# A change to a kernel

A Trainium2 kernel in raw Bass. Each change is traced through the code before it is run; then its result is given, and at the end why.

## The inputs

From the reference program:

~~~python
kernel_name = 'mk_xattn_ffn_d1_seqx_r8_a387e3'
~~~

The reference program's inputs, by name, type and shape:

~~~text
x: float32 [4, 512, 128]
ctx_1024: float32 [4, 154, 128]
L0_xattn_qkv_w: float32 [384, 128]
L0_xattn_qkv_b: float32 [384]
L0_xattn_sa_out_w: float32 [128, 128]
L0_xattn_sa_out_b: float32 [128]
L0_xattn_in_proj_w: float32 [384, 128]
L0_xattn_in_proj_b: float32 [384]
L0_xattn_mha_out_w: float32 [128, 128]
L0_xattn_mha_out_b: float32 [128]
L0_xattn_lin1_w: float32 [512, 128]
L0_xattn_lin1_b: float32 [512]
L0_xattn_lin2_w: float32 [128, 512]
L0_xattn_lin2_b: float32 [128]
L0_xattn_ln1_g: float32 [128]
L0_xattn_ln1_b: float32 [128]
L0_xattn_ln2_g: float32 [128]
L0_xattn_ln2_b: float32 [128]
L0_xattn_ln3_g: float32 [128]
L0_xattn_ln3_b: float32 [128]
L0_ffn_router_w: float32 [128, 8]
L0_ffn_router_b: float32 [8]
L0_ffn_w1: float32 [8, 128, 512]
L0_ffn_b1: float32 [8, 512]
L0_ffn_gate: float32 [8, 512]
L0_ffn_w2: float32 [8, 512, 128]
L0_ffn_b2: float32 [8, 128]
L0_ffn_sw1: float32 [128, 256]
L0_ffn_sb1: float32 [256]
L0_ffn_sgate: float32 [256]
L0_ffn_sw2: float32 [256, 128]
L0_ffn_sb2: float32 [128]
L0_ffn_shared_weight: float32 []
L0_ffn_ln_g: float32 [128]
L0_ffn_ln_b: float32 [128]
~~~

## The kernel

This version passes the check below. Parts that the changes do not touch are left out, as marked.

~~~python
from contextlib import ExitStack
import concourse.bass as bass
from concourse import mybir
ALU = mybir.AluOpType
ACT = mybir.ActivationFunctionType
AX = mybir.AxisListType
F32 = mybir.dt.float32
F32R = mybir.dt.float32r
U32 = mybir.dt.uint32
I32 = mybir.dt.int32
P = 128
EPS = 1e-5
DVE_STEPS = 138
COMB_STEPS = 30
PREP_STEPS = 12
class Chain:
    def __init__(self, eng, sem, per=0, turn=0, done=0):
        self.eng, self.sem, self.per, self.turn, self.done, self.n = eng, sem, per, turn, done, 0
    def step(self, instruction):
        instruction.then_inc(self.sem, 1)
        self.n += 1
    def settle(self):
        self.eng.wait_ge(self.sem, self.turn * self.per + self.done + self.n)
    def link(self, instruction):
        self.step(instruction)
        self.settle()
# ... lines 27 to 31 left out
):
    B, S, D = x.shape
    M = ctx_1024.shape[1]
    E, _, F = w1.shape
    FF = lin1_w.shape[0]
    FS = sw1.shape[1]
    H = 8
    DH = D // H
    TB = S // P
    NT = B * TB
    MT = M - P
    HG = 4
    Q = P // HG
    MP = P + Q
    FC = F // P
    FFC = FF // P
    FSC = FS // P
    K2 = 2
    TOKENS = NT * P
    REG = TOKENS + P
    TILES = 40
    ROW = 132
    W_COL, I_COL = D, D + 1
    U = 2
    RU = 4
    assert D == P and S % P == 0 and B % U == 0 and TILES % RU == 0 and H * DH == P
    assert TILES >= K2 * NT + E - 1 and DH < Q and MT <= Q
    C_B1 = 0
    C_B2 = C_B1 + E * F
    C_SB2 = C_B2 + E * D
    C_BR = C_SB2 + D
    C_L2 = C_BR + E
    C_MO = C_L2 + D
    C_QK = C_MO + D
    C_END = C_QK + 2 * D
    IDLE = TILES - K2 * NT
    assert NT == IDLE + E
    rows = nc.dram_tensor("dispatched_rows", [E * REG + IDLE * P, ROW], F32).ap()
    pads = nc.dram_tensor("padding_rows", [E * P, ROW], F32).ap()
    results = nc.dram_tensor("expert_results", [K2 * TOKENS + NT * P, D], F32).ap()
    with ExitStack() as ctx:
        def sb(name, shape, dt=F32):
            return ctx.enter_context(nc.sbuf_tensor(name, shape, dt))
        def sem(name):
            return ctx.enter_context(nc.semaphore(name))
        def sides(name):
            return [sem(f"{name}{u}") for u in range(U)]
        def pair(name, shape, dt=F32):
            return [sb(f"{name}{u}", shape, dt) for u in range(U)]
        SL = TB * P
        GS = HG + 1
        pT = pair("pT", [P, GS, SL])
# ... lines 84 to 86 left out
            def __init__(self, ap):
                self.ap, self.at = ap, 0
            def cut(self, n, p=P):
                self.at += n
                assert self.at <= self.ap.shape[1]
                return self.ap[0:p, self.at - n:self.at]
# ... lines 93 to 98 left out
        wl1 = early.cut(FFC * D).rearrange("p (k c) -> p k c", k=FFC)
        wl2 = early.cut(FF)
        early = Space(flat[1])
        ctx_main = early.cut(B * D).rearrange("p (b c) -> p b c", b=B)
        ctx_tail = early.cut(B * D, MT).rearrange("p (b c) -> p b c", b=B)
        sel0 = early.cut(H * P).rearrange("p (h c) -> p h c", h=H)
        w1g = sb("w1g", [P, E * F])
        w2s = sb("w2s", [P, E * F])
        GH = 2
        gate_bc = sb("gate_bc", [P, GH * F])
        sw1s = sb("sw1s", [P, FS])
        sw2s = sb("sw2s", [P, FSC, D])
        wr = sb("wr", [P, E])
        T_SAO, T_Q, T_K, T_V, T_MO, T_L1, T_L2 = 0, 1, 2, 3, 4, 5, 5 + FFC
        NTR = T_L2 + FFC
# ... lines 114 to 125 left out
        col_sbg = sb("col_sbg", [P, FSC])
        col_sw = sb("col_sw", [P, 1])
        sig = sb("sig", [P, 1])
        qkvb = sb("qkvb", [P, 3])
        BC = ("sab", "vb2", "g1", "b1", "g2", "b2", "g3", "b3", "g4", "b4")
        bc = {name: sb("bc_" + name, [P, D]) for name in BC}
        N1, N2 = E * F // P, E * D // P
        NV = N1 + N2 + 5
        bcol = sb("bcol", [P, NV])
        gcol = sb("gcol", [P, N1])
        bcol_hi = sb("bcol_hi", [P, NV], F32R)
        bcol_lo = sb("bcol_lo", [P, NV], F32R)
        br_row = sb("br_row", [2, E])
        br_hi = sb("br_hi", [2, E], F32R)
        mrow = sb("mrow", [2, 1])
        brow = sb("brow", [P, C_END], F32R)
        ident = sb("ident", [P, P])
        before = sb("before", [P, P])
        onef = sb("onef", [P, P])
        one2 = sb("one2", [P, P], F32R)
# ... lines 146 to 165 left out
        h0b = pair("h0b", [P, TB, D])
# ... lines 167 to 180 left out
        x1, x2 = h0, h0b
        assert 2 * HG == H
        flat3 = lambda ap: ap.rearrange("p t d -> p (t d)")
        av = [[flat3(h0b[u][:, :, :]), flat3(y[u][:, :, :])] for u in range(U)]
        junk = pair("junk", [P, D])
        xt = [kb[0][:, k * ROW:(k + 1) * ROW] for k in range(RU)]
        yt = [h0b[0][:, k, :] for k in range(RU)]
        hx = [pT[u][:, 0] for u in range(U)]
        hxT = [pT[u][:, 1] for u in range(U)]
        hs = [pT[u][:, 0:FSC] for u in range(U)]
        xtT = [actT[u][:, 0:P] for u in range(U)]
        late = Space(flat[0][:, 2 * SL:])
        lgm, pr, oh0, oh1, key, picks, tot, incl, slot, cmp, tmp = [late.cut(NT * E) for _ in range(11)]
        late = Space(flat[1][:, 2 * SL:])
        tcmp = late.cut(TILES * E).rearrange("p (j e) -> p j e", j=TILES)
# ... lines 196 to 203 left out
        meta = sb("meta", [P, 2, TILES], I32)
# ... lines 205 to 208 left out
        quad = [ctx.enter_context(nc.psum_tensor(f"quad{u}", [P, 4, 512], F32)) for u in range(U)]
        bank = [[quad[u][:, k, :] for k in range(4)] for u in range(U)]
        in_x, in_w, in_ctx, in_late = sem("in_x"), sem("in_w"), sem("in_ctx"), sem("in_late")
        in_vec, in_col = sem("in_vec"), sem("in_col")
        in_w1, in_w2, in_gate, gate_used = sem("in_w1"), sem("in_w2"), sem("in_gate"), sem("gate_used")
# ... lines 214 to 216 left out
        mm_pr, mm_sb, bcol_set, brow_set = sem("mm_pr"), sem("mm_sb"), sem("bcol_set"), sem("brow_set")
# ... lines 218 to 230 left out
        lg_ps, lg_set = sides("lg_ps"), sides("lg_set")
        max0_set, ex_set, picks_set, rank_ps = sem("max0_set"), sem("ex_set"), sem("picks_set"), sem("rank_ps")
        dve_rout, slots_set, meta_set = sem("dve_rout"), sem("slots_set"), sem("meta_set")
        rows_out, pads_out, pads_set = sem("rows_out"), sem("pads_out"), sem("pads_set")
        hs_ps, hs_set, sh_ps, sh_set = sides("hs_ps"), sides("hs_set"), sides("sh_ps"), sides("sh_set")
        xt_in, y_set, y_out = ([sem(f"{s}{k}") for k in range(RU)] for s in ("xt_in", "y_set", "y_out"))
        xt_ps, xt_sb, up_ps, h_set = sides("xt_ps"), sides("xt_sb"), sides("up_ps"), sides("h_set")
        hT_ps, hT_sb, dn_ps, y_up = sides("hT_ps"), sides("hT_sb"), sides("dn_ps"), sides("y_up")
        yk_in, fin_set, fin_out = sides("yk_in"), sides("fin_set"), sides("fin_out")
        cv_var, cv_rstd = sides("cv_var"), sides("cv_rstd")
        TURNS = B // U
        ETURNS = TILES // RU
        PT = RU // U
        N_COL = 14
        SEGS = (C_SB2, C_L2, C_MO, C_QK, C_QK + D)
        x_v = x.rearrange("b (t p) d -> p (b t) d", p=P)
        out_v = out.rearrange("b (t p) d -> p (b t) d", p=P)
        res_v = results.rearrange("(t p) d -> p t d", p=P)
        def column(v):
            return v.rearrange("(c p) -> p c", p=P)
        def apart(eng):
            eng.sem_inc(unread, 1)
        block = ctx.enter_context(nc.Block())
        @block.sync
        def _(sp):
# ... lines 256 to 273 left out
            sp.wait_ge(bcol_set, 2)
            sp.wait_ge(pool_consts, 1)
            for r, part in enumerate((bcol_hi, bcol_lo)):
                def put(at, n, cols):
                    sp.dma_start(brow[r:r + 1, at:at + n].bitcast(F32), cols.bitcast(F32)).then_inc(brow_set, 16)
                for k, at in enumerate(SEGS):
                    put(at, D, part[:, N1 + N2 + k:N1 + N2 + k + 1])
                put(C_B1, E * F, part[:, 0:N1])
                put(C_B2, E * D, part[:, N1:N1 + N2])
            for e in range(E):
                sp.dma_start(w1g[:, e * F:(e + 1) * F], w1[e]).then_inc(in_w1, 16)
            for g in range(E // GH):
                if g:
                    sp.wait_ge(gate_used, g)
                sp.dma_start(gate_bc[:, :], gate[g * GH:(g + 1) * GH, :].rearrange("e f -> (e f)")
                             .partition_broadcast(P)).then_inc(in_gate, 16)
            for e in range(E):
                sp.dma_start(w2s[:, e * F:(e + 1) * F].rearrange("p (c d) -> p c d", d=D),
                             w2[e].rearrange("(c p) d -> p c d", p=P)).then_inc(in_w2, 16)
            sp.wait_ge(meta_set, 1)
            for e in range(E):
                n = sp.value_load(cnti[0:1, e:e + 1], min_val=0, max_val=TOKENS)
                sp.dma_start(rows[bass.ds(n + e * REG, P), :], pads[e * P:(e + 1) * P, :]).then_inc(pads_out, 16)
            sp.wait_ge(pads_out, 16 * (E + 2))
            sp.wait_ge(rows_out, 16 * K2 * NT)
            def load_tile(j, k):
                at = sp.value_load(meta[0:1, 1, bass.ds(j, 1)], min_val=0, max_val=E * REG + (IDLE - 1) * P)
                sp.dma_start(xt[k], rows[bass.ds(at, P), :]).then_inc(xt_in[k], 16)
            for k in range(RU):
                load_tile(k, k)
            with sp.Fori(0, ETURNS - 1) as it:
                for k in range(RU):
                    sp.wait_ge(y_out[k], (it + 1) * 16)
                    load_tile((it + 1) * RU + k, k)
            for k in range(RU):
                sp.wait_ge(y_out[k], 16 * ETURNS)
            def load_results(b, u):
                for k in range(K2):
                    sp.dma_start(yk[k][u], res_v[:, bass.ds(b * TB + k * NT, TB), :]).then_inc(yk_in[u], 16)
            def store(b, u):
                sp.dma_start(out_v[:, bass.ds(b * TB, TB), :], fin[u][:, :, :]).then_inc(fin_out[u], 16)
            for u in range(U):
                load_results(u, u)
# ... lines 317 to 327 left out
        def _(pool):
            g = nc.gpsimd
            g.memset(brow[:, :].bitcast(F32), 0.0).then_inc(pool_consts, 1)
            link = Chain(pool, pool_consts, done=1)
            link.step(g.memset(ident[:, :], 0.0))
# ... lines 333 to 374 left out
            for u in range(U):
                link.step(g.memset(nmT[u][:, :].bitcast(F32), 0.0))
            pool.wait_ge(pads_out, 16 * 2)
            for k in range(K2):
                link.step(g.iota(row_buf[k][:, :, I_COL:I_COL + 1].bitcast(I32), pattern=[[P, NT]],
# ... lines 380 to 383 left out
            def rstd_of(u, var_sem, rstd_sem, n):
                pool.wait_ge(var_sem[u], n)
                g.tensor_tensor(rstd[u][:, :], ve[u][:, :], nhalf[:, :], ALU.pow).then_inc(rstd_sem[u], 1)
            def wide(name):
                return bc[name][:, :].unsqueeze(1).to_broadcast([P, TB, D])
            pool.wait_ge(in_vec, 16 * len(BC))
            pool.wait_ge(k_sb, 2)
            pool.wait_ge(v_sb, 3)
            with pool.Fori(0, TURNS) as it:
                for u in range(U):
# ... lines 394 to 400 left out
                for u in range(U):
                    b = it * U + u
                    pool.wait_ge(h0_set[u], it + 1)
                    g.tensor_tensor(h0b[u][:, :, :], h0[u][:, :, :], wide("sab"), ALU.add).then_inc(h0b_set[u], 1)
                for u in range(U):
                    rstd_of(u, ln_var, ln_rstd, it * 5 + 2)
# ... lines 407 to 426 left out
                for u in range(U):
                    b = it * U + u
                    pool.wait_ge(n_set[u], it + 1)
                    for k in range(K2):
                        g.tensor_copy(row_buf[k][:, bass.ds(b * TB, TB), 0:D], y[u][:, :, :])\
                         .then_inc(row_set[u], 1)
            pool.wait_ge(in_w1, 16 * E)
            for e in range(E):
                if e % GH == 0:
                    pool.wait_ge(in_gate, 16 * (e // GH + 1))
                ins = g.tensor_tensor(w1g[:, e * F:(e + 1) * F], w1g[:, e * F:(e + 1) * F],
                                      gate_bc[:, (e % GH) * F:(e % GH + 1) * F], ALU.mult)
                if e % GH == GH - 1:
                    ins.then_inc(gate_used, 1)
            pool.wait_ge(slots_set, 1)
            for u in range(U):
                pool.wait_ge(row_set[u], K2 * TURNS)
            for t in range(NT):
                for k in range(K2):
                    pool.indirect_dma_start(rows[:, :], bass.IndirectOffsetOnAxis(idx[:, k, t:t + 1], 0),
                                            row_buf[k][:, t, :], None).then_inc(rows_out, 16)
            with pool.Fori(0, ETURNS) as it:
                for k in range(RU):
                    pool.wait_ge(y_set[k], it + 1)
                    apart(pool)
                    pool.indirect_dma_start(
                        results[:, :], bass.IndirectOffsetOnAxis(xt[k][:, I_COL:I_COL + 1].bitcast(U32), 0),
                        yt[k], None).then_inc(y_out[k], 16)
            with pool.Fori(0, TURNS) as it:
                for u in range(U):
                    rstd_of(u, cv_var, cv_rstd, it + 1)
        @block.scalar
        def _(act):
            a = nc.scalar
            flatv = lambda v: v.rearrange("e f -> (e f)").rearrange("(p c) -> p c", p=P)
            act.dma_start(qkvb[:, :], column(qkv_b), allow_slow_non_contiguous=True).then_inc(in_col, 16)
            act.dma_start(col_bq2[:, :], column(in_proj_b[0:D])).then_inc(in_col, 16)
            act.dma_start(col_bk2[:, :], column(in_proj_b[D:2 * D])).then_inc(in_col, 16)
            act.dma_start(col_l1b[:, :], column(lin1_b), allow_slow_non_contiguous=True).then_inc(in_col, 16)
            act.dma_start(bcol[:, 0:N1], flatv(b1)).then_inc(in_col, 16)
            act.dma_start(gcol[:, :], flatv(gate)).then_inc(in_col, 16)
            act.dma_start(bcol[:, N1:N1 + N2], flatv(b2)).then_inc(in_col, 16)
            for k, vec in enumerate((sb2, lin2_b, mha_out_b)):
                act.dma_start(bcol[:, N1 + N2 + k:N1 + N2 + k + 1], column(vec)).then_inc(in_col, 16)
            act.dma_start(col_sg[:, :], column(sgate), allow_slow_non_contiguous=True).then_inc(in_col, 16)
            act.dma_start(col_sb1[:, :], column(sb1), allow_slow_non_contiguous=True).then_inc(in_col, 16)
            act.dma_start(col_sw[:, :], shared_weight.partition_broadcast(P)).then_inc(in_col, 16)
            act.dma_start(br_row[:, :], router_b.partition_broadcast(2)).then_inc(in_col, 16)
            vecs = dict(sab=sa_out_b, vb2=in_proj_b[2 * D:3 * D], g1=ln1_g, b1=ln1_b, g2=ln2_g, b2=ln2_b,
                        g3=ln3_g, b3=ln3_b, g4=ln_g, b4=ln_b)
            for name in BC:
                act.dma_start(bc[name][:, :], vecs[name].partition_broadcast(P)).then_inc(in_vec, 16)
            act.wait_ge(in_col, 16 * N_COL)
            a.activation(sig[:, :], col_sw[:, :], ACT.Exp, scale=-1.0).then_inc(act_prep, 1)
            act.wait_ge(prep_done, 1)
            for k in range(2):
                act.wait_ge(k_ps, k + 1)
                a.activation(kT[:, 2 * k:2 * k + 2, 0:M],
                             bank[0][2 + k][:, 0:2 * M].rearrange("p (b m) -> p b m", b=2),
                             ACT.Identity, bias=col_bk2[:, :]).then_inc(k_sb, 1)
            def evacuate(u, turn, nth, src, dst):
                act.wait_ge(tr_ps[u], turn * 5 + nth)
                a.copy(dst, src).then_inc(tr_sb[u], 1)
            with act.Fori(0, TURNS) as it:
                for u in range(U):
                    evacuate(u, it, 1, bank[u][0], actT[u][:, :])
                for u in range(U):
                    act.wait_ge(sc_set[u], it + 1)
                    for t in range(TB):
                        ins = a.activation(esc[u][:, t:t + 1], sdot[u][:, t:t + 1], ACT.Exp,
# ... lines 497 to 500 left out
                for u in range(U):
                    act.wait_ge(q_sb[u], it + 1)
                    a.copy(qTr[u][:, :], qT[u][:, :]).then_inc(qr_sb[u], 1)
                for gr in range(2):
                    for r in range(3):
                        n = gr * 3 + r
                        for u in range(U):
                            act.wait_ge(st_ps[u], it * 6 + n + 1)
                            for i in range(2 if r < 2 else 1):
                                ins = a.activation(pT[u][:, 2 * r + i, :], bank[u][2 * (n % 2) + i], ACT.Exp)
                            ins.then_inc(e_set[u], 1)
                    for u in range(U):
                        act.wait_ge(av_ps[u], it * 2 + gr + 1)
                        a.copy(av[u][gr], bank[u][1 + 2 * gr]).then_inc(av_sb[u], 1)
                for u in range(U):
# ... lines 516 to 518 left out
                for c in range(FFC):
                    for u in range(U):
                        act.wait_ge(l1_ps[u], it * FFC + c + 1)
                        a.activation(pT[u][:, c, :], bank[u][c], ACT.Relu,
                                     bias=col_l1b[:, c:c + 1]).then_inc(l1_sb[u], 1)
                for u in range(U):
                    b = it * U + u
                    evacuate(u, it, 5, bank[u][0], actT[u][:, :])
                    a.copy(flat3(nT_all[:, bass.ds(b * TB, TB), :]), bank[u][0]).then_inc(nT_set[u], 1)
            act.wait_ge(max0_set, 1)
            a.activation(pr, lgm, ACT.Exp).then_inc(ex_set, 1)
            with act.Fori(0, TURNS) as it:
                for u in range(U):
                    act.wait_ge(hs_ps[u], it + 1)
                    for c in range(FSC):
                        ins = a.activation(hs[u][:, c, :], bank[u][c], ACT.Gelu,
                                           bias=col_sbg[:, c:c + 1], scale=col_sg[:, c:c + 1])
                    ins.then_inc(hs_set[u], 1)
            for u in range(U):
                act.wait_ge(sh_ps[u], TURNS)
            with act.Fori(0, ETURNS) as it:
                for k in range(RU):
                    u, n = k % U, it * PT + k // U
                    act.wait_ge(up_ps[u], n + 1)
                    a.activation(hx[u], bank[u][1], ACT.Gelu).then_inc(h_set[u], 1)
        @block.vector
        def _(dve):
            v = nc.vector
            prep = Chain(dve, dve_prep)
            dve.wait_ge(prep_done, 1)
            prep.step(v.tensor_copy(sel[:, :, :], sel0))
# ... lines 550 to 560 left out
                dve.wait_ge(cT_ps, k + 1)
                src = bank[1][k][:, 0:2 * M].rearrange("p (b m) -> p b m", b=2)
                v.tensor_copy(cT[:, 2 * k:2 * k + 2, :], src)
                for r in range(HG):
                    ins = v.tensor_copy(cTr[:, 2 * k:2 * k + 2, r, 0:MT], src[:, :, P:M])
                ins.then_inc(cT_sb, 1)
            dve.wait_ge(mm_pr, 1)
            v.tensor_copy(mm[:, :], bank[1][2][:, 0:2 * D]).then_inc(mm_sb, 1)
            dve.wait_ge(in_col, 16 * N_COL)
            prep.step(v.tensor_copy(bcol[:, NV - 2:NV], bank[1][3][:, 0:2]))
            prep.step(v.tensor_tensor(bcol[:, 0:N1], bcol[:, 0:N1], gcol[:, :], ALU.mult))
            prep.step(v.tensor_copy(br_hi[:, :], br_row[:, :]))
            prep.step(v.tensor_tensor(col_sbg[:, :], col_sb1[:, :], col_sg[:, :], ALU.mult))
            dve.wait_ge(act_prep, 1)
            prep.step(v.tensor_scalar(sig[:, :], sig[:, :], 1.0, None, ALU.add))
            prep.settle()
            v.tensor_copy(bcol_hi[:, :], bcol[:, :]).then_inc(bcol_set, 1)
            prep.step(v.reciprocal(sig[:, :], sig[:, :]))
            prep.step(v.scalar_tensor_tensor(out=brow[0:2, C_BR:C_BR + E], in0=br_hi[:, :].bitcast(F32),
# ... lines 580 to 583 left out
            bv = bc["vb2"][:, :].rearrange("p (h d) -> p h d", d=DH)
            dve.wait_ge(in_vec, 16 * len(BC))
            dve.wait_ge(v_ps, 2)
            for b in range(B):
# ... lines 588 to 603 left out
            def stats(sources, var_sem, link):
# ... lines 605 to 614 left out
                for u, _ in sources:
                    v.tensor_scalar(ve[u][:, :], mv[u][:, :, 1], EPS, None, ALU.add).then_inc(var_sem[u], 1)
            def tiles_of(b, t):
                return x_all[:, bass.ds(b * TB + t, 1), :].rearrange("p t d -> p (t d)")
            def normed(u, src, dst, done):
                for t in range(TB):
                    ins = v.tensor_scalar(dst[:, t, :], src(t), mv[u][:, t, 0:1], rstd[u][:, t:t + 1],
                                          ALU.subtract, ALU.mult)
                ins.then_inc(done, 1)
            def scaled(u, gain, link):
                for t in range(TB):
                    link.step(v.scalar_tensor_tensor(out=y[u][:, t, :], in0=y[u][:, t, :],
                                                     scalar=mv[u][:, t, 0:1], in1=bc[gain][:, :],
                                                     op0=ALU.subtract, op1=ALU.mult))
            dve.wait_ge(in_x, 16 * B)
            with dve.Fori(0, TURNS) as it:
# ... lines 631 to 662 left out
                stats([(u, lambda t, u=u: y[u][:, t, :]) for u in both], ln_var, link)
                def affine(nth, gain, bias, dst, done):
                    for u in both:
                        scaled(u, gain, link)
# ... lines 667 to 793 left out
            r.link(v.tensor_copy(meta[:, 1, :], toff))
            v.tensor_copy(meta[:, 0, :], teid).then_inc(meta_set, 1)
            with dve.Fori(0, TURNS) as it:
                for u in range(U):
                    dve.wait_ge(sh_ps[u], it + 1)
                    v.tensor_scalar(flat3(nT_all[:, bass.ds((it * U + u) * TB, TB), :]), bank[u][2], sig[:, :], None,
                                    ALU.mult).then_inc(sh_set[u], 1)
            with dve.Fori(0, ETURNS) as it:
                for n in range(PT):
                    side = [(n * U + u, u, it * PT + n) for u in range(U)]
                    for k, u, i in side:
                        dve.wait_ge(xt_ps[u], i + 1)
                        v.tensor_copy(xtT[u], bank[u][0][:, 0:P]).then_inc(xt_sb[u], 1)
                    for k, u, i in side:
                        dve.wait_ge(hT_ps[u], i + 1)
                        v.tensor_copy(hxT[u], bank[u][2]).then_inc(hT_sb[u], 1)
                    for k, u, i in side:
                        dve.wait_ge(dn_ps[u], i + 1)
                        v.tensor_scalar(yt[k], bank[u][3][:, 0:D], xt[k][:, W_COL:W_COL + 1], None,
                                        ALU.mult).then_inc(y_set[k], 1)
            with dve.Fori(0, TURNS) as it:
                link = Chain(dve, dve_comb, COMB_STEPS, it)
                both = range(U)
                tiles = lambda ap, u: ap[:, bass.ds((it * U + u) * TB, TB), :]
                for u in both:
                    dve.wait_ge(yk_in[u], 16 * K2 * (it + 1))
# ... lines 820 to 844 left out
        def _(pe):
            t_ = nc.tensor
            def mul(out, lhsT, rhs, start=True, stop=True):
                return t_.matmul(out, lhsT, rhs, start=start, stop=stop, skip_group_check=True)
            pe.wait_ge(prep_done, 1)
# ... lines 850 to 863 left out
            pe.wait_ge(wt_sb, 1)
            pe.wait_ge(in_col, 16 * N_COL)
            mul(bank[1][2][:, 0:D], wqkv[:, 0], wqkv[:, 1])
            mul(bank[1][2][:, D:2 * D], wqkv[:, 2], wt[:, T_SAO, :])
            mul(bank[1][3][:, 0:1], wqkv[:, 0], qkvb[:, 1:2], stop=False)
            mul(bank[1][3][:, 0:1], wqkv[:, 1], qkvb[:, 0:1], start=False)
            mul(bank[1][3][:, 1:2], wt[:, T_SAO, :], qkvb[:, 2:3]).then_inc(mm_pr, 1)
            pe.wait_ge(wt_sb, 4)
            for k in range(2):
                pe.wait_ge(cT_sb, k + 1)
                mul(bank[0][2 + k][:, 0:2 * M], wt[:, T_K, :],
                    cT[:, 2 * k:2 * k + 2, :].rearrange("p b m -> p (b m)")).then_inc(k_ps, 1)
            for b in range(B):
                ins = mul(bank[0][0][:, b * D:(b + 1) * D], cT[:, b, 0:P], wt[:, T_V, :])
# ... lines 878 to 882 left out
            def transpose4(u, k, src, done):
                for t in range(TB):
                    ins = t_.transpose(bank[u][k][:, t * P:(t + 1) * P], src(t), ident[:, :])
                ins.then_inc(done, 1)
            def biased(out, at, n, stop=False):
                return mul(out, one2[:, :], brow[:, at:at + n], stop=stop)
            pe.wait_ge(k_sb, 2)
            pe.wait_ge(v_sb, 3)
            pe.wait_ge(mm_sb, 1)
            pe.wait_ge(brow_set, 16 * 14)
            pe.wait_ge(dve_prep, PREP_STEPS)
            pe.wait_ge(in_late, 16 * 3)
            with pe.Fori(0, TURNS) as it:
                both = range(U)
                for u in both:
                    pe.wait_ge(h0_set[u], it + 1)
# ... lines 899 to 909 left out
                for u in both:
                    pe.wait_ge(tr_sb[u], it * 5 + 2)
                    mul(bank[u][1], wt[:, T_Q, :], actT[u][:, :]).then_inc(q_ps[u], 1)
                for t in range(TB):
                    for u in both:
# ... lines 915 to 981 left out
                for u in both:
                    pe.wait_ge(tr_sb[u], it * 5 + 4)
                    for c in range(FFC):
                        mul(bank[u][c], wt[:, T_L1 + c, :], actT[u][:, :]).then_inc(l1_ps[u], 1)
                for u in both:
                    pe.wait_ge(l1_sb[u], it * FFC + FFC)
# ... lines 988 to 1010 left out
            mul(bank[0][3][:, 0:NT * E], before[:, :], picks)
            mul(bank[0][3][:, NT * E:2 * NT * E], onef[:, :], picks).then_inc(rank_ps, 1)
            with pe.Fori(0, TURNS) as it:
                for u in range(U):
# ... lines 1015 to 1025 left out
                                      start=False, stop=c == FSC - 1)
                    ins.then_inc(sh_ps[u], 1)
                for u in range(U):
                    pe.wait_ge(sh_set[u], it + 1)
            pe.wait_ge(slots_set, 1)
            pe.wait_ge(meta_set, 1)
            pe.wait_ge(gate_used, E // GH)
            pe.wait_ge(in_w2, 16 * E)
            with pe.Fori(0, ETURNS) as it:
                for n in range(PT):
                    side = [(n * U + u, u, it * PT + n) for u in range(U)]
                    ex = [pe.value_load(meta[0:1, 0, bass.ds(it * RU + k, 1)], min_val=0, max_val=E - 1)
                          for k, _, _ in side]
                    for k, u, i in side:
                        pe.wait_ge(xt_in[k], 16 * (it + 1))
                        t_.transpose(bank[u][0][:, 0:P], xt[k][:, 0:D], ident[:, :]).then_inc(xt_ps[u], 1)
                    for k, u, i in side:
                        pe.wait_ge(xt_sb[u], i + 1)
                        mul(bank[u][1], one2[:, :], brow[:, bass.ds(ex[u] * F + C_B1, F)], stop=False)
                        mul(bank[u][1], xtT[u], w1g[:, bass.ds(ex[u] * F, F)], start=False).then_inc(up_ps[u], 1)
                    for k, u, i in side:
                        pe.wait_ge(h_set[u], i + 1)
                        for c in range(FC):
                            ins = t_.transpose(bank[u][2][:, c * P:(c + 1) * P], hx[u][:, c * P:(c + 1) * P],
                                               ident[:, :])
                        ins.then_inc(hT_ps[u], 1)
                    for k, u, i in side:
                        pe.wait_ge(hT_sb[u], i + 1)
                        mul(bank[u][3][:, 0:D], one2[:, :], brow[:, bass.ds(ex[u] * D + C_B2, D)], stop=False)
                        for c in range(FC):
                            ins = mul(bank[u][3][:, 0:D], hxT[u][:, c * P:(c + 1) * P],
                                      w2s[:, bass.ds(ex[u] * F + c * D, D)], start=False, stop=c == FC - 1)
                        ins.then_inc(dn_ps[u], 1)
_NAMES = [
    "x", "ctx_1024",
    *("L0_xattn_" + n for n in (
        "qkv_w", "qkv_b", "sa_out_w", "sa_out_b", "in_proj_w", "in_proj_b", "mha_out_w", "mha_out_b",
        "lin1_w", "lin1_b", "lin2_w", "lin2_b", "ln1_g", "ln1_b", "ln2_g", "ln2_b", "ln3_g", "ln3_b")),
    *("L0_ffn_" + n for n in (
# ... lines 1065 to 1067 left out
def kernel(**inputs):
# ... lines 1069 to 1073 left out
    for name in _NAMES:
# ... lines 1075 to 1078 left out
        args.append(nc.dram_tensor(f"in_{name}", a.shape, mybir.dt.from_np(a.dtype), kind="ExternalInput").ap())
    shape = inputs["x"].shape
    args.append(nc.dram_tensor("out_x", shape, F32, kind="ExternalOutput").ap())
# ... lines 1082 to 1085 left out
~~~

## The check

Each version is built for the chip and then run in the instruction-level simulator with its race detector on. The run must end, and the outputs must be finite and agree with the reference within bounds. A version can fail by a data race, a semaphore race, a deadlock, NaN or inf, wrong values, a read of memory that it has not written, or a refusal by the build. The simulator fills memory that was never written with NaN and refuses most reads of bytes that still belong to an earlier tile. The race detector takes semaphore waits and drains, with what follows from them, as order. Queue order serves between TensorE's matmuls and transposes, except in the row-tile case below; on another engine it does not order a compute instruction's write after an earlier compute instruction's read, whatever the distance. It also counts as data races, when nothing orders them, two engines on one PSUM bank and 32-partition quadrant, reads included; two matmuls from different row tiles of one tiling mode into one bank and quadrant; and two Pool instructions in which different Q7 cores both read or both write the same 16 partitions, the cores being counted from each operand's start partition. A wait on an engine's compute instruction covers its earlier compute instructions. Most reads of SBUF or PSUM bytes last written under another tensor's name are refused, padding included.

## Change 1, to the kernel above

~~~diff
--- before.py
+++ after.py
@@ -46,6 +46,7 @@
     FC = F // P
     FFC = FF // P
     FSC = FS // P
+    WE = F + FC
     K2 = 2
     TOKENS = NT * P
     REG = TOKENS + P
@@ -53,11 +54,12 @@
     ROW = 132
     W_COL, I_COL = D, D + 1
     U = 2
-    RU = 4
-    assert D == P and S % P == 0 and B % U == 0 and TILES % RU == 0 and H * DH == P
+    RU = 6
+    WB = 3
+    assert D == P and S % P == 0 and B % U == 0 and H * DH == P
+    assert RU % WB == 0 and RU % 2 == 0
     assert TILES >= K2 * NT + E - 1 and DH < Q and MT <= Q
-    C_B1 = 0
-    C_B2 = C_B1 + E * F
+    C_B2 = 0
     C_SB2 = C_B2 + E * D
     C_BR = C_SB2 + D
     C_L2 = C_BR + E
@@ -102,7 +104,8 @@
         ctx_main = early.cut(B * D).rearrange("p (b c) -> p b c", b=B)
         ctx_tail = early.cut(B * D, MT).rearrange("p (b c) -> p b c", b=B)
         sel0 = early.cut(H * P).rearrange("p (h c) -> p h c", h=H)
-        w1g = sb("w1g", [P, E * F])
+        w1g = sb("w1g", [P, E, WE])
+        wbuf = sb("wbuf", [P, WB, WE])
         w2s = sb("w2s", [P, E * F])
         GH = 2
         gate_bc = sb("gate_bc", [P, GH * F])
@@ -129,10 +132,11 @@
         qkvb = sb("qkvb", [P, 3])
         BC = ("sab", "vb2", "g1", "b1", "g2", "b2", "g3", "b3", "g4", "b4")
         bc = {name: sb("bc_" + name, [P, D]) for name in BC}
-        N1, N2 = E * F // P, E * D // P
-        NV = N1 + N2 + 5
+        b1row = sb("b1row", [E * FC, P])
+        grow = sb("grow", [E * FC, P])
+        N2 = E * D // P
+        NV = N2 + 5
         bcol = sb("bcol", [P, NV])
-        gcol = sb("gcol", [P, N1])
         bcol_hi = sb("bcol_hi", [P, NV], F32R)
         bcol_lo = sb("bcol_lo", [P, NV], F32R)
         br_row = sb("br_row", [2, E])
@@ -184,9 +188,8 @@
         av = [[flat3(h0b[u][:, :, :]), flat3(y[u][:, :, :])] for u in range(U)]
         junk = pair("junk", [P, D])
         xt = [kb[0][:, k * ROW:(k + 1) * ROW] for k in range(RU)]
-        yt = [h0b[0][:, k, :] for k in range(RU)]
-        hx = [pT[u][:, 0] for u in range(U)]
-        hxT = [pT[u][:, 1] for u in range(U)]
+        yt = [h0b[k % U][:, k // U, :] for k in range(RU)]
+        hT = [pT[u][:, 1] for u in range(U)]
         hs = [pT[u][:, 0:FSC] for u in range(U)]
         xtT = [actT[u][:, 0:P] for u in range(U)]
         late = Space(flat[0][:, 2 * SL:])
@@ -234,13 +237,13 @@
         rows_out, pads_out, pads_set = sem("rows_out"), sem("pads_out"), sem("pads_set")
         hs_ps, hs_set, sh_ps, sh_set = sides("hs_ps"), sides("hs_set"), sides("sh_ps"), sides("sh_set")
         xt_in, y_set, y_out = ([sem(f"{s}{k}") for k in range(RU)] for s in ("xt_in", "y_set", "y_out"))
-        xt_ps, xt_sb, up_ps, h_set = sides("xt_ps"), sides("xt_sb"), sides("up_ps"), sides("h_set")
-        hT_ps, hT_sb, dn_ps, y_up = sides("hT_ps"), sides("hT_sb"), sides("dn_ps"), sides("y_up")
+        xt_ps, xt_sb, w_sb, up_ps = sem("xt_ps"), sem("xt_sb"), sem("w_sb"), sem("up_ps")
+        h_set, dn_ps, b1_set, b1_ps = sem("h_set"), sem("dn_ps"), sem("b1_set"), sem("b1_ps")
         yk_in, fin_set, fin_out = sides("yk_in"), sides("fin_set"), sides("fin_out")
         cv_var, cv_rstd = sides("cv_var"), sides("cv_rstd")
         TURNS = B // U
         ETURNS = TILES // RU
-        PT = RU // U
+        assert TILES - ETURNS * RU >= 2
         N_COL = 14
         SEGS = (C_SB2, C_L2, C_MO, C_QK, C_QK + D)
         x_v = x.rearrange("b (t p) d -> p (b t) d", p=P)
@@ -277,11 +280,10 @@
                 def put(at, n, cols):
                     sp.dma_start(brow[r:r + 1, at:at + n].bitcast(F32), cols.bitcast(F32)).then_inc(brow_set, 16)
                 for k, at in enumerate(SEGS):
-                    put(at, D, part[:, N1 + N2 + k:N1 + N2 + k + 1])
-                put(C_B1, E * F, part[:, 0:N1])
-                put(C_B2, E * D, part[:, N1:N1 + N2])
+                    put(at, D, part[:, N2 + k:N2 + k + 1])
+                put(C_B2, E * D, part[:, 0:N2])
             for e in range(E):
-                sp.dma_start(w1g[:, e * F:(e + 1) * F], w1[e]).then_inc(in_w1, 16)
+                sp.dma_start(w1g[:, e, 0:F], w1[e]).then_inc(in_w1, 16)
             for g in range(E // GH):
                 if g:
                     sp.wait_ge(gate_used, g)
@@ -301,12 +303,15 @@
                 sp.dma_start(xt[k], rows[bass.ds(at, P), :]).then_inc(xt_in[k], 16)
             for k in range(RU):
                 load_tile(k, k)
-            with sp.Fori(0, ETURNS - 1) as it:
+            with sp.Fori(1, ETURNS) as it:
                 for k in range(RU):
-                    sp.wait_ge(y_out[k], (it + 1) * 16)
-                    load_tile((it + 1) * RU + k, k)
+                    sp.wait_ge(y_out[k], it * 16)
+                    load_tile(it * RU + k, k)
+            for k in range(TILES - ETURNS * RU):
+                sp.wait_ge(y_out[k], 16 * ETURNS)
+                load_tile(ETURNS * RU + k, k)
             for k in range(RU):
-                sp.wait_ge(y_out[k], 16 * ETURNS)
+                sp.wait_ge(y_out[k], 16 * len(range(k, TILES, RU)))
             def load_results(b, u):
                 for k in range(K2):
                     sp.dma_start(yk[k][u], res_v[:, bass.ds(b * TB + k * NT, TB), :]).then_inc(yk_in[u], 16)
@@ -434,7 +439,7 @@
             for e in range(E):
                 if e % GH == 0:
                     pool.wait_ge(in_gate, 16 * (e // GH + 1))
-                ins = g.tensor_tensor(w1g[:, e * F:(e + 1) * F], w1g[:, e * F:(e + 1) * F],
+                ins = g.tensor_tensor(w1g[:, e, 0:F], w1g[:, e, 0:F],
                                       gate_bc[:, (e % GH) * F:(e % GH + 1) * F], ALU.mult)
                 if e % GH == GH - 1:
                     ins.then_inc(gate_used, 1)
@@ -445,13 +450,17 @@
                 for k in range(K2):
                     pool.indirect_dma_start(rows[:, :], bass.IndirectOffsetOnAxis(idx[:, k, t:t + 1], 0),
                                             row_buf[k][:, t, :], None).then_inc(rows_out, 16)
+            def store_tile(turn, k):
+                pool.wait_ge(y_set[k], turn + 1)
+                apart(pool)
+                pool.indirect_dma_start(
+                    results[:, :], bass.IndirectOffsetOnAxis(xt[k][:, I_COL:I_COL + 1].bitcast(U32), 0),
+                    yt[k], None).then_inc(y_out[k], 16)
             with pool.Fori(0, ETURNS) as it:
                 for k in range(RU):
-                    pool.wait_ge(y_set[k], it + 1)
-                    apart(pool)
-                    pool.indirect_dma_start(
-                        results[:, :], bass.IndirectOffsetOnAxis(xt[k][:, I_COL:I_COL + 1].bitcast(U32), 0),
-                        yt[k], None).then_inc(y_out[k], 16)
+                    store_tile(it, k)
+            for k in range(TILES - ETURNS * RU):
+                store_tile(ETURNS, k)
             with pool.Fori(0, TURNS) as it:
                 for u in range(U):
                     rstd_of(u, cv_var, cv_rstd, it + 1)
@@ -463,11 +472,11 @@
             act.dma_start(col_bq2[:, :], column(in_proj_b[0:D])).then_inc(in_col, 16)
             act.dma_start(col_bk2[:, :], column(in_proj_b[D:2 * D])).then_inc(in_col, 16)
             act.dma_start(col_l1b[:, :], column(lin1_b), allow_slow_non_contiguous=True).then_inc(in_col, 16)
-            act.dma_start(bcol[:, 0:N1], flatv(b1)).then_inc(in_col, 16)
-            act.dma_start(gcol[:, :], flatv(gate)).then_inc(in_col, 16)
-            act.dma_start(bcol[:, N1:N1 + N2], flatv(b2)).then_inc(in_col, 16)
+            act.dma_start(b1row[:, :], b1.rearrange("e (c p) -> (e c) p", p=P)).then_inc(in_col, 16)
+            act.dma_start(grow[:, :], gate.rearrange("e (c p) -> (e c) p", p=P)).then_inc(in_col, 16)
+            act.dma_start(bcol[:, 0:N2], flatv(b2)).then_inc(in_col, 16)
             for k, vec in enumerate((sb2, lin2_b, mha_out_b)):
-                act.dma_start(bcol[:, N1 + N2 + k:N1 + N2 + k + 1], column(vec)).then_inc(in_col, 16)
+                act.dma_start(bcol[:, N2 + k:N2 + k + 1], column(vec)).then_inc(in_col, 16)
             act.dma_start(col_sg[:, :], column(sgate), allow_slow_non_contiguous=True).then_inc(in_col, 16)
             act.dma_start(col_sb1[:, :], column(sb1), allow_slow_non_contiguous=True).then_inc(in_col, 16)
             act.dma_start(col_sw[:, :], shared_weight.partition_broadcast(P)).then_inc(in_col, 16)
@@ -536,11 +545,16 @@
                     ins.then_inc(hs_set[u], 1)
             for u in range(U):
                 act.wait_ge(sh_ps[u], TURNS)
+            def gelu_tile(j, k):
+                for c in range(FC):
+                    act.wait_ge(up_ps, j * FC + c + 1)
+                    a.activation(hT[k % 2][:, c * P:(c + 1) * P], bank[k % 2][1][:, c * P:(c + 1) * P], ACT.Gelu,
+                                 bias=wbuf[:, k % WB, F + c:F + c + 1]).then_inc(h_set, 1)
             with act.Fori(0, ETURNS) as it:
                 for k in range(RU):
-                    u, n = k % U, it * PT + k // U
-                    act.wait_ge(up_ps[u], n + 1)
-                    a.activation(hx[u], bank[u][1], ACT.Gelu).then_inc(h_set[u], 1)
+                    gelu_tile(it * RU + k, k)
+            for k in range(TILES - ETURNS * RU):
+                gelu_tile(ETURNS * RU + k, k)
         @block.vector
         def _(dve):
             v = nc.vector
@@ -564,11 +578,14 @@
                 for r in range(HG):
                     ins = v.tensor_copy(cTr[:, 2 * k:2 * k + 2, r, 0:MT], src[:, :, P:M])
                 ins.then_inc(cT_sb, 1)
+            dve.wait_ge(in_col, 16 * N_COL)
+            v.tensor_tensor(b1row[:, :], b1row[:, :], grow[:, :], ALU.mult).then_inc(b1_set, 1)
             dve.wait_ge(mm_pr, 1)
             v.tensor_copy(mm[:, :], bank[1][2][:, 0:2 * D]).then_inc(mm_sb, 1)
-            dve.wait_ge(in_col, 16 * N_COL)
             prep.step(v.tensor_copy(bcol[:, NV - 2:NV], bank[1][3][:, 0:2]))
-            prep.step(v.tensor_tensor(bcol[:, 0:N1], bcol[:, 0:N1], gcol[:, :], ALU.mult))
+            dve.wait_ge(b1_ps, 1)
+            prep.step(v.tensor_copy(w1g[:, :, F:WE],
+                                    bank[1][2][:, 0:E * FC].rearrange("p (e c) -> p e c", c=FC)))
             prep.step(v.tensor_copy(br_hi[:, :], br_row[:, :]))
             prep.step(v.tensor_tensor(col_sbg[:, :], col_sb1[:, :], col_sg[:, :], ALU.mult))
             dve.wait_ge(act_prep, 1)
@@ -798,19 +815,36 @@
                     dve.wait_ge(sh_ps[u], it + 1)
                     v.tensor_scalar(flat3(nT_all[:, bass.ds((it * U + u) * TB, TB), :]), bank[u][2], sig[:, :], None,
                                     ALU.mult).then_inc(sh_set[u], 1)
+            def copy_weights(j, k):
+                e = dve.value_load(meta[0:1, 0, bass.ds(j, 1)], min_val=0, max_val=E - 1)
+                v.tensor_copy(wbuf[:, k % WB, :], w1g[:, bass.ds(e, 1), :].rearrange("p e c -> p (e c)"))\
+                 .then_inc(w_sb, 1)
+            def copy_tokens(j, k):
+                dve.wait_ge(xt_ps, j + 1)
+                v.tensor_copy(xtT[k % 2], bank[k % 2][0][:, 0:P]).then_inc(xt_sb, 1)
+            def weigh(j, k):
+                dve.wait_ge(dn_ps, j + 1)
+                v.tensor_scalar(yt[k % RU], bank[k % 2][3][:, 0:D], xt[k % RU][:, W_COL:W_COL + 1], None,
+                                ALU.mult).then_inc(y_set[k % RU], 1)
+            def dve_step(j, k):
+                copy_tokens(j + 1, k + 1)
+                weigh(j - 1, k - 1)
+                copy_weights(j + 2, k + 2)
+            dve.wait_ge(meta_set, 1)
+            dve.wait_ge(gate_used, E // GH)
+            for j in range(WB - 1):
+                copy_weights(j, j)
+            copy_tokens(0, 0)
+            copy_tokens(1, 1)
+            copy_weights(2, 2)
             with dve.Fori(0, ETURNS) as it:
-                for n in range(PT):
-                    side = [(n * U + u, u, it * PT + n) for u in range(U)]
-                    for k, u, i in side:
-                        dve.wait_ge(xt_ps[u], i + 1)
-                        v.tensor_copy(xtT[u], bank[u][0][:, 0:P]).then_inc(xt_sb[u], 1)
-                    for k, u, i in side:
-                        dve.wait_ge(hT_ps[u], i + 1)
-                        v.tensor_copy(hxT[u], bank[u][2]).then_inc(hT_sb[u], 1)
-                    for k, u, i in side:
-                        dve.wait_ge(dn_ps[u], i + 1)
-                        v.tensor_scalar(yt[k], bank[u][3][:, 0:D], xt[k][:, W_COL:W_COL + 1], None,
-                                        ALU.mult).then_inc(y_set[k], 1)
+                for k in range(1, RU + 1):
+                    dve_step(it * RU + k, k)
+            for j in range(ETURNS * RU + 1, TILES - 2):
+                dve_step(j, j)
+            copy_tokens(TILES - 1, TILES - 1)
+            for j in range(TILES - 3, TILES):
+                weigh(j, j)
             with dve.Fori(0, TURNS) as it:
                 link = Chain(dve, dve_comb, COMB_STEPS, it)
                 both = range(U)
@@ -868,6 +902,9 @@
             mul(bank[1][3][:, 0:1], wqkv[:, 0], qkvb[:, 1:2], stop=False)
             mul(bank[1][3][:, 0:1], wqkv[:, 1], qkvb[:, 0:1], start=False)
             mul(bank[1][3][:, 1:2], wt[:, T_SAO, :], qkvb[:, 2:3]).then_inc(mm_pr, 1)
+            pe.wait_ge(b1_set, 1)
+            pe.wait_ge(mm_sb, 1)
+            t_.transpose(bank[1][2][:, 0:E * FC], b1row[:, :], ident[0:E * FC, 0:E * FC]).then_inc(b1_ps, 1)
             pe.wait_ge(wt_sb, 4)
             for k in range(2):
                 pe.wait_ge(cT_sb, k + 1)
@@ -889,7 +926,7 @@
             pe.wait_ge(k_sb, 2)
             pe.wait_ge(v_sb, 3)
             pe.wait_ge(mm_sb, 1)
-            pe.wait_ge(brow_set, 16 * 14)
+            pe.wait_ge(brow_set, 16 * 2 * (len(SEGS) + 1))
             pe.wait_ge(dve_prep, PREP_STEPS)
             pe.wait_ge(in_late, 16 * 3)
             with pe.Fori(0, TURNS) as it:
@@ -1029,33 +1066,40 @@
                     pe.wait_ge(sh_set[u], it + 1)
             pe.wait_ge(slots_set, 1)
             pe.wait_ge(meta_set, 1)
-            pe.wait_ge(gate_used, E // GH)
             pe.wait_ge(in_w2, 16 * E)
+            def up(j, k):
+                pe.wait_ge(w_sb, j + 1)
+                pe.wait_ge(xt_sb, j + 1)
+                for c in range(FC):
+                    mul(bank[k % 2][1][:, c * P:(c + 1) * P], wbuf[:, k % WB, c * P:(c + 1) * P],
+                        xtT[k % 2]).then_inc(up_ps, 1)
+            def turn_tokens(j, k, uses):
+                pe.wait_ge(xt_in[k % RU], 16 * uses)
+                t_.transpose(bank[k % 2][0][:, 0:P], xt[k % RU][:, 0:D], ident[:, :]).then_inc(xt_ps, 1)
+            def down(j, k):
+                e = pe.value_load(meta[0:1, 0, bass.ds(j, 1)], min_val=0, max_val=E - 1)
+                o = bank[k % 2][3][:, 0:D]
+                mul(o, one2[:, :], brow[:, bass.ds(e * D + C_B2, D)], stop=False)
+                for c in range(FC):
+                    pe.wait_ge(h_set, j * FC + c + 1)
+                    ins = mul(o, hT[k % 2][:, c * P:(c + 1) * P], w2s[:, bass.ds(e * F + c * D, D)],
+                              start=False, stop=c == FC - 1)
+                ins.then_inc(dn_ps, 1)
+            def pe_step(j, k, uses):
+                up(j, k)
+                turn_tokens(j + 1, k + 1, uses)
+                down(j - 1, k - 1)
+            turn_tokens(0, 0, 1)
+            up(0, 0)
+            turn_tokens(1, 1, 1)
             with pe.Fori(0, ETURNS) as it:
-                for n in range(PT):
-                    side = [(n * U + u, u, it * PT + n) for u in range(U)]
-                    ex = [pe.value_load(meta[0:1, 0, bass.ds(it * RU + k, 1)], min_val=0, max_val=E - 1)
-                          for k, _, _ in side]
-                    for k, u, i in side:
-                        pe.wait_ge(xt_in[k], 16 * (it + 1))
-                        t_.transpose(bank[u][0][:, 0:P], xt[k][:, 0:D], ident[:, :]).then_inc(xt_ps[u], 1)
-                    for k, u, i in side:
-                        pe.wait_ge(xt_sb[u], i + 1)
-                        mul(bank[u][1], one2[:, :], brow[:, bass.ds(ex[u] * F + C_B1, F)], stop=False)
-                        mul(bank[u][1], xtT[u], w1g[:, bass.ds(ex[u] * F, F)], start=False).then_inc(up_ps[u], 1)
-                    for k, u, i in side:
-                        pe.wait_ge(h_set[u], i + 1)
-                        for c in range(FC):
-                            ins = t_.transpose(bank[u][2][:, c * P:(c + 1) * P], hx[u][:, c * P:(c + 1) * P],
-                                               ident[:, :])
-                        ins.then_inc(hT_ps[u], 1)
-                    for k, u, i in side:
-                        pe.wait_ge(hT_sb[u], i + 1)
-                        mul(bank[u][3][:, 0:D], one2[:, :], brow[:, bass.ds(ex[u] * D + C_B2, D)], stop=False)
-                        for c in range(FC):
-                            ins = mul(bank[u][3][:, 0:D], hxT[u][:, c * P:(c + 1) * P],
-                                      w2s[:, bass.ds(ex[u] * F + c * D, D)], start=False, stop=c == FC - 1)
-                        ins.then_inc(dn_ps[u], 1)
+                for k in range(1, RU + 1):
+                    pe_step(it * RU + k, k, it + (k + 1) // RU + 1)
+            for j in range(ETURNS * RU + 1, TILES - 1):
+                pe_step(j, j, (j + 1) // RU + 1)
+            up(TILES - 1, TILES - 1)
+            down(TILES - 2, TILES - 2)
+            down(TILES - 1, TILES - 1)
 _NAMES = [
     "x", "ctx_1024",
     *("L0_xattn_" + n for n in (
~~~

### Trace

**Step 1. The hunks in order.**
- Constants: `WE = F + FC`, `RU = 6`, `WB = 3`; `C_B1` goes and `C_B2 = 0`.
- `w1g` becomes `[P, E, WE]`; `wbuf` `[P, WB, WE]` is new; `b1row` and `grow` are new; `gcol` goes and `bcol` shrinks.
- `yt` spreads over both sides of `h0b`; `hT` replaces `hx` and `hxT`.
- The semaphores `xt_ps`, `xt_sb`, `w_sb`, `up_ps`, `h_set`, `dn_ps` become single; `b1_set` and `b1_ps` are new.
- SP: fewer `put` calls, new `w1g` slices, a remainder in `load_tile`.
- Pool: new `w1g` slices, `store_tile` with a remainder.
- ACT: two DMA targets change; `gelu_tile` runs per 128-column chunk, with a bias from `wbuf`.
- DVE: the product of `b1row` and `grow`, a copy of its transpose into `w1g[:, :, F:WE]`, a new expert pipeline.
- PE: a transpose into `bank[1][2]`, the `brow_set` count, and `up`, `turn_tokens`, `down`.

**Step 2. Sizes.** `NT == IDLE + E` with `IDLE = 40 - 2*NT` is met by E = 8, NT = 16. The old `a.activation(hx[u], bank[u][1], ACT.Gelu)` pairs a 512-wide bank with a matmul of width `F`, so F = 512 and FC = 4. Then WE = 516, E*FC = 32, ETURNS = 6, with 4 tiles left over (36 to 39). `brow` loses 16 KiB per partition and `wbuf` adds about 6 KiB; space falls overall. The declared width of `kb` is left out, so whether six rows of 132 fit is not shown.

**Step 3. Prologue for b1.** `in_col` still has 14 DMAs: four, then `b1row`, `grow`, `b2`, three vectors, and four more. DVE waits for all of them, multiplies `b1row` and increments `b1_set`. It then waits `mm_pr`, copies `mm` and increments `mm_sb`. PE issues `mm_pr`, waits `b1_set` and `mm_sb`, and transposes `[32, 128]` into `bank[1][2][:, 0:32]`. Does this form a cycle? No: `b1_set` comes before DVE's `mm_pr` wait, and `b1_ps` is awaited after `mm_sb`. DVE reads `bank[1][3]` meanwhile, another bank, after `mm_pr`. The copy into `w1g` waits `b1_ps`. One prep step is removed and one added, so `PREP_STEPS` stays 12. `prep.settle()` orders that copy before later DVE reads.

**Step 4. `brow_set`.** There are five SEGS plus `C_B2`, for two parts: 12 DMAs, and the new wait is `16 * 2 * 6`. It agrees. Nothing printed reads the removed `C_B1` region any more.

**Step 5. Weights ring.** `copy_weights(j + 2)` rewrites slot (j+2)%3, last used by tile j-1. Just before it, `weigh(j - 1)` waits `dn_ps` at j. `down(j-1)` waited for all four gelus of tile j-1, and those followed `up(j-1)`. So both readers of the slot are finished. Trip j = 1: slot 0 is rewritten after `dn_ps` 1. Middle j = 18: slot 2 of tile 17 is free at `dn_ps` 18. Last j = 37: tile 39 into slot 0 after `dn_ps` 37. The ring closes. The data in `w1g[:, e, 0:F]` is final through `gate_used`, awaited at `E // GH` = 4.

**Step 6. Tokens and tiles.** `turn_tokens(j+1)` overwrites bank 0 of side (j+1)%2, last read by `copy_tokens(j-1)`; `up(j)` has waited `xt_sb` at j+1, which covers it. `copy_tokens(j+1)` overwrites `xtT` last read by `up(j-1)`; its `xt_ps` wait is on a later PE instruction. `hT[j%2]`, last read by `down(j-2)`, is rewritten after `up_ps` of `up(j)`, which PE issues later than `down(j-2)`. Bank 3 in `down(j-1)` was read by `weigh(j-3)`; `up(j)` waited `w_sb` at j+1, whose `copy_weights(j)` follows `weigh(j-3)` on DVE. These close.

**Step 7. Counts.** PE with k = 5 turns tile it*6+6, slot 0, `uses` = it+2: the reload. At it = 5 this is tile 36, use 7, loaded by the SP tail after `y_out[0]` reaches 96. The PE tail does j = 37 and 38, then `up(39)`, `down(38)`, `down(39)`. The DVE tail does j = 37, tokens 39, and weighs 37, 38, 39. ACT and Pool run 36 + 4. No count is short and no cycle appears.

**Step 8. Inside one tile, bank 1.** `up` does, for c = 0 to 3, `mul(bank[k % 2][1][:, c * P:(c + 1) * P], ...).then_inc(up_ps, 1)`. ACT does `act.wait_ge(up_ps, j * FC + c + 1)` and reads `bank[k % 2][1][:, c * P:(c + 1) * P]`. All four chunks are 128 fp32 columns of one 512-column tensor row, hence one 2 KiB PSUM bank, over all 128 partitions.

Does anything hold back matmul c+1 while ACT reads chunk c? For tile 0: matmul 0 writes columns 0 to 127 and `up_ps` becomes 1. ACT is released and reads those columns. PE's next instruction, matmul 1, writes columns 128 to 255 of the same bank; the loop `for c in range(FC)` has no wait in it. Its only waits, `w_sb` and `xt_sb`, stand before the loop. ACT's read of chunk 0 waits for `up_ps` 1, not 4, so it is not ordered after matmuls 1 to 3 either.

The Trainium skill's page "PSUM — Partial Sum Buffer" states that a TensorE write and a ScalarE read of the same bank and quadrant at once raise a collision even at disjoint columns, and that guards must go by bank and quadrant, not by address. The check counts such an unordered pair as a data race. The next PE wait that covers the gelu is `h_set` in `down(j)`, after all four matmuls. Middle tile 18 behaves the same on side 0: gelu chunk 0 waits for 73, while matmuls reach 74 to 76 unguarded. Last tile 39, side 1: gelu chunk 0 waits for 157, and matmuls 158 to 160 have no wait between them. So the pair is unordered in every tile.

**Step 9. The step across tiles.** `up(j)` against the gelus of tile j-2 is ordered by `down(j-2)`, which waited `h_set` at (j-1)*4. The fault is thus only within a tile. `down` accumulates into bank 3 with DVE reading after its last matmul, so that bank is clean.

**Step 10. Weighing.** The prologue, ring, counts and arithmetic hold: out is W1 chunk transposed times tokens, with the bias per partition f, matching `hT` as the left operand of `down`. The chunked hand-off through one bank has no order between ACT's read and PE's next write, on every schedule, from tile 0 on. Nothing printed fails before it. The forecast is a data race as a PSUM bank conflict on `bank[k % 2][1]`.

Verdict before the run: it fails with a data race (chance of passing: 4 in 100).

### Result

The version failed with a data race.

~~~text
PsumBankConflict: PSUM bank conflict (core 0): Activation READ(quad0) and the earlier PE WRITE(quad0) both use PSUM bank 1, partitions 0-31, and nothing orders them: the earlier instruction is PE instruction #632 and engine Activation is only synchronized with PE instructions through #629.
Prior Instruction I-2788 :  PE Matmult out=[dt.float32@quad0_set+896:[[2048, 128], [1, 128]]] in=[dt.float32@actT0_set:[[512, 128], [1, 128]], dt.float32@wbuf_set+384:[[1548, 128], [1, 128]]] start_tensor_calc=True stop_tensor_calc=True tile_size=(128, 128) tile_position=(0, 0)  update:S[up_ps]++1
Current Instruction I-1145 : ACT Activation wait:S[up_ps]>=R[Activation_tmp_1142] out=[dt.float32@pT0_set+512:[[2560, 128], [1, 128]]] in=[dt.float32@quad0_set+512:[[2048, 128], [1, 128]], dt.float32@wbuf_set+512:[[1548, 128], [1, 1]], 1, 0] func=ActivationFunctionType.Gelu  update:S[h_set]++1
~~~

## Trying a fix

Step 8 found it: ACT, synchronized through PE #629 (chunk 0), reads `quad0_set+512` while #632 writes chunk 3 at +896, same bank. Gelu needs all four counts. Step 6's bank-3 order also lapses at `down(39)`: no `up(40)` covers `weigh(37)`, so PE needs `y_set[1]` at 7.

~~~diff
--- before.py
+++ after.py
@@ -547,6 +547,6 @@
                 act.wait_ge(sh_ps[u], TURNS)
             def gelu_tile(j, k):
+                act.wait_ge(up_ps, j * FC + FC)
                 for c in range(FC):
-                    act.wait_ge(up_ps, j * FC + c + 1)
                     a.activation(hT[k % 2][:, c * P:(c + 1) * P], bank[k % 2][1][:, c * P:(c + 1) * P], ACT.Gelu,
                                  bias=wbuf[:, k % WB, F + c:F + c + 1]).then_inc(h_set, 1)
@@ -1100,4 +1100,5 @@
             up(TILES - 1, TILES - 1)
             down(TILES - 2, TILES - 2)
+            pe.wait_ge(y_set[(TILES - 3) % RU], (TILES - 3) // RU + 1)
             down(TILES - 1, TILES - 1)
 _NAMES = [
~~~

Every gelu now follows its tile's fourth matmul, and `up(j)` follows `down(j-2)`, which waited for the older gelus, so bank 1 is ordered both ways. The tail wait counts tiles 1, 7 to 37, seven increments; `weigh(37)` needs only `down(37)`, issued earlier, so no cycle arises. No space is added. The remaining risk is a reuse of `kb[0]` or `h0b[1]` in lines left out. Chance of passing: 85 in 100.

The patched version passed the check.

The run confirms that the two edits pass together (the patched version was not run on a chip). The patch cures the bank-1 fault, giving up the overlap of a tile's later matmuls with its earlier gelus. The bank-3 wait mends the tail, but no run tested it alone. The forecast says "needs only `down(37)`", but DVE first runs `copy_tokens(39)`, which waits for `turn_tokens(39)`; PE issues that earlier too, so no cycle arises.

## Why change 1 failed

The deciding rule is the Trainium skill's PSUM page: a TensorE write and a ScalarE read in one bank and quadrant collide even at disjoint columns. Measured on trn2, such pairs raise `PSUM_COLLISION` and mostly spoil the read, so the version is unsafe on a chip wherever the two overlap. In the older kernel one `up_ps` increment followed the last matmul of the pair, and a single gelu read the whole bank.

The trace in hindsight. The forecast was right. Step 8 decided it, and its counts recount correctly: 73 against 74 to 76, and 157 against 158 to 160.

Two steps are false at the tail. Step 6 says of bank 3 "These close", and step 9 says "that bank is clean" and "only within a tile". `down(39)` rewrites `bank[1][3]`, read by `weigh(37)`. `up(39)` waits for `w_sb` 40 and `xt_sb` 40, and both `copy_weights(39)` and `copy_tokens(39)` precede `weigh(37)`, so nothing orders that pair (read from the code; no run reported it). In the older kernel the `hT_sb` wait before each tile's bank-3 matmuls gave this order, since DVE had by then weighed that side's previous tile.

Step 1 has a slip without effect: `w_sb` does not become single, it is new.

Step 2 left the width of `kb` open; the result shows that the build went through.

To carry over. When a matmul hand-off is split into chunks, check that no chunk still to be written shares a PSUM bank and quadrant with the chunk already being read, unless a wait orders that write and the read. When a pipeline has a drained tail, recheck each buffer reuse there, since the steady step's covering waits may be missing.
